# A change to a kernel

A Trainium2 kernel in raw Bass. Each change is traced through the code before it is run; then its result is given, and at the end why.

## The inputs

The reference program's inputs, by name, type and shape:

~~~text
x: float32 [6250, 256]
src: int32 [206250]
dst: int32 [206250]
edge_type_8: int32 [206250]
L0_gnn_weights: float32 [3, 8, 256, 256]
L0_gnn_roots: float32 [3, 256, 256]
L0_gnn_biases: float32 [3, 256]
L0_mix_ln1_g: float32 [256]
L0_mix_ln1_b: float32 [256]
L0_mix_Wx: float32 [256, 256]
L0_mix_bx: float32 [256]
L0_mix_Wq: float32 [32, 4]
L0_mix_Wk: float32 [32, 4]
L0_mix_Wv: float32 [32, 32]
L0_mix_Wo: float32 [256, 256]
L0_mix_bo: float32 [256]
L0_mix_ln2_g: float32 [256]
L0_mix_ln2_b: float32 [256]
L0_mix_W1: float32 [256, 1024]
L0_mix_b1: float32 [1024]
L0_mix_W2: float32 [1024, 256]
L0_mix_b2: float32 [256]
L0_ffn_router_w: float32 [8, 256]
L0_ffn_w1: float32 [8, 256, 256]
L0_ffn_b1: float32 [8, 256]
L0_ffn_w2: float32 [8, 256, 256]
L0_ffn_b2: float32 [8, 256]
~~~

## The kernel

This version passes the check below. Parts that the changes do not touch are left out, as marked.

~~~python
import numpy as np
import concourse.bass as bass
from concourse import mybir
from concourse.alu_op_type import AluOpType as ALU
from contextlib import ExitStack
FP32 = mybir.dt.float32
I32 = mybir.dt.int32
U32 = mybir.dt.uint32
ACT = mybir.ActivationFunctionType
AX = mybir.AxisListType
EPS = 1e-5
WIN = 125
# ... lines 13 to 20 left out
def gps_program(nc, t):
    nodes, D = t["x"].shape
# ... lines 23 to 54 left out
    with ExitStack() as ctx:
# ... lines 56 to 177 left out
        ps_tr = ps("ps_tr", [128, 512])
        ps_y = [ps(f"ps_y{i}", [128, 512]) for i in range(2)]
        ps_a = ps("ps_a", [128, 512])
        ps_b = ps("ps_b", [128, 512])
        ps_c = ps("ps_c", [128, 512])
# ... lines 183 to 215 left out
        y_done = sem("y_done")
        y_evac_act = sem("y_evac_act")
        y_evac_dve = sem("y_evac_dve")
# ... lines 219 to 242 left out
        qT_done = sem("qT_done")
        qT_ready = sem("qT_ready")
# ... lines 245 to 248 left out
        res_ready = sem("res_ready")
        res_stored = sem("res_stored")
        tanh_ready = sem("tanh_ready")
        t_ready = sem("t_ready")
        logits_done = sem("logits_done")
        lmax_ready = sem("lmax_ready")
        rexp_ready = sem("rexp_ready")
        comb_ready = sem("comb_ready")
        combT_done = sem("combT_done")
        combT_ready = sem("combT_ready")
        b2_done = sem("b2_done")
        up_done = sem("up_done")
        act_done = sem("act_done")
        down_done = sem("down_done")
        acc_done = sem("acc_done")
        out_stored = [sem(f"out_stored{i}") for i in range(2)]
        class Chain:
            def __init__(self, s, eng):
                self.s, self.eng, self.n = s, eng, 0
            def __call__(self, ins, base=0):
                self.n += 1
                ins.then_inc(self.s, 1)
                self.eng.wait_ge(self.s, base + self.n)
        EDGE_DMAS = (3 if full_blocks else 2) * 3 + 3
        N_MIX = 3 + 5 + 3 + 2 + 4 * 3 + 1
        def apart(eng):
            eng.sem_inc(waits_apart, 1)
        def stored_before(phase, turn, parity=0):
            whole = 32 if phase == 0 else 48
            earlier = (32 + 48 * (phase - 1)) * (NW // 2) if phase else 0
            return earlier + turn * whole + (4 * 16 * phase if parity else 0)
        S_CHAIN, P2_CHAIN, P3_CHAIN, R_CHAIN = 3, 15, 13, 9
        block = ctx.enter_context(nc.Block())
        def read_int(eng, at, top):
            ap = bounds[0:1, bass.ds(at, 1)] if not isinstance(at, int) else bounds[0:1, at:at + 1]
            return eng.value_load(ap, min_val=0, max_val=top)
        PREP_AT, ROWS_AT = 6, 7
        BOUNDS_AT = ROWS_AT + TB + 2
        LAST_TOP = (UNITS - 1) * NW
        MORE_TOP = 3 * NW * UNITS + 1
        def window(w):
            return (w, w % 2, w // 2)
        def products_before(phase, w):
            return w * 4 if phase == 0 else 4 * NW + ((phase - 1) * NW + w) * 5
        def dve_blocks_before(phase, w):
            return w if phase == 0 else NW + ((phase - 1) * NW + w) * 2
        def windows(eng, body, tail):
            last = None
            for w in range(NW):
                cur = window(w)
                body(cur, last)
# ... lines 300 to 306 stand in the diff
                sp.dma_start(x_bufs[i][:, :], t["x"][i * WIN:(i + 1) * WIN, :]).then_inc(x0_loaded[i], 16)
            sp.wait_ge(x0_loaded[3], 16)
            for b in range(4):
                sp.wait_ge(W0_loaded[b], 16 * K)
            sp.wait_ge(prep_zeroed, 1)
            for name, dst in (("src", prep_i), ("edge_type_8", prep_t), ("dst", prep_d)):
                a = t[name]
                v = dst[:, 0:TB * 128].rearrange("p (b f) -> p b f", f=128)
                if full_blocks:
                    sp.dma_start(v[:, 0:full_blocks, :], a[0:full_blocks * 128 * TILE]
                                 .rearrange("(b p f) -> p b f", p=128, f=TILE)).then_inc(edges_loaded, 16)
                sp.dma_start(v[0:last_rows, full_blocks, :],
                             a[full_blocks * 128 * TILE:full_tiles * TILE]
                             .rearrange("(p f) -> p f", f=TILE)).then_inc(edges_loaded, 16)
                sp.dma_start(v[last_rows:last_rows + 1, full_blocks, 0:rest],
                             a[full_tiles * TILE:edges].rearrange("(p f) -> p f", p=1)).then_inc(edges_loaded, 16)
            a = t["dst"]
            sp.dma_start(order_a[0:SP_, :], a.rearrange("(p f) -> p f", p=SP_)).then_inc(edges_loaded, 16)
            sp.dma_start(order_b[0:SP_ - 1, :], a[1:1 + (SP_ - 1) * ordC]
                         .rearrange("(p f) -> p f", p=SP_ - 1)).then_inc(edges_loaded, 16)
            sp.dma_start(order_b[SP_ - 1:SP_, 0:ordC - 1], a[1 + (SP_ - 1) * ordC:edges]
                         .rearrange("(p f) -> p f", p=1)).then_inc(edges_loaded, 16)
            for l in range(3):
                sp.dma_start(bias_bc[:, l, :], t["L0_gnn_biases"][l:l + 1, :].broadcast_to([WIN, D])
                              ).then_inc(gnn_bias_loaded, 16)
            sp.wait_ge(consts_made, 5)
            n_mix = 0
            def mix(dst, src):
                nonlocal n_mix
                n_mix += 1
                sp.dma_start(dst, src).then_inc(mix_loaded, 16)
            mix(root0, t["L0_gnn_roots"][0].rearrange("(k p) e -> p k e", p=128))
            mix(Wx[:, :, :], t["L0_mix_Wx"].rearrange("(k p) e -> p k e", p=128))
            mix(Wo[:, :, :], t["L0_mix_Wo"].rearrange("(k p) e -> p k e", p=128))
            for i, name in enumerate(("ln1_g", "ln1_b", "bx", "ln2_g", "ln2_b")):
                mix(vector_rows[i * K:(i + 1) * K, :], t["L0_mix_" + name].rearrange("(k p) -> k p", p=128))
            at = 5 * K + FJ
            mix(vector_rows[5 * K:at, :], t["L0_mix_b1"].rearrange("(j p) -> j p", p=128))
            mix(vector_rows[at:at + E * K, :], t["L0_ffn_b1"].rearrange("e (k p) -> (e k) p", p=128))
            mix(vector_rows[at + E * K:NV, :], t["L0_ffn_router_w"].rearrange("e (k p) -> (e k) p", p=128))
            mix(mix_bc[:, 0, :], t["L0_mix_bo"].unsqueeze(0).broadcast_to([WIN, D]))
            mix(mix_bc[:, 1, :], t["L0_mix_b2"].unsqueeze(0).broadcast_to([WIN, D]))
            for j in range(4):
                mix(Wqkv[j * DH:(j + 1) * DH, j * KR:(j + 1) * KR], t["L0_mix_Wq"])
                mix(Wqkv[j * DH:(j + 1) * DH, QK + j * KR:QK + (j + 1) * KR], t["L0_mix_Wk"])
                mix(Wqkv[j * DH:(j + 1) * DH, 2 * QK + j * DH:2 * QK + (j + 1) * DH], t["L0_mix_Wv"])
            mix(b2e[:, :], t["L0_ffn_b2"])
            assert n_mix == N_MIX
            sp.wait_ge(bounds_done, 1)
            passes = read_int(sp, PASSES, NW)
# ... lines 357 to 440 left out
        def _(act):
            def evac_y(phase, win, blocks):
                w, parity, turn = win
                T = w + phase * NW
                if 0 in blocks and not (phase == 0 and isinstance(w, int) and w < 2):
                    act.wait_ge(table_stored[parity], stored_before(phase, turn, parity))
                for b in blocks:
                    act.wait_ge(y_done, products_before(phase, w) + (ORDERS[phase].index(b) + 1))
                    nc.scalar.copy(y_stage[parity][:, b * 2 * D:(b + 1) * 2 * D],
                                   BANK[phase][b][0:WIN, 0:2 * D]).then_inc(y_evac_act, 1)
            def store_y(phase, win):
# ... lines 452 to 454 left out
                act.wait_ge(y_evac_dve, dve_blocks_before(phase, w + 1))
# ... lines 456 to 461 left out
            def evac_and_store(phase, win):
# ... lines 463 to 467 left out
                evac_y(phase, win, (0,))
                act.wait_ge(y_evac_act, (phase * NW + w) * 3 + 1)
                act.wait_ge(y_evac_dve, dve_blocks_before(phase, w) + 1)
                store(0, 4)
                if phase:
                    act.wait_ge(y_evac_dve, dve_blocks_before(phase, w) + 2)
                    act.dma_start(rows(base_dram[phase - 1], w), y_stage[parity][:, R * D:ROWS * D]
                                  ).then_inc(table_stored[parity], 16)
                evac_y(phase, win, (2,))
                act.wait_ge(y_evac_act, (phase * NW + w) * 3 + 2)
                store(4, 6)
                evac_y(phase, win, (3,))
# ... lines 480 to 483 left out
            def copy_hT(phase, win, function=ACT.Copy):
                w, parity, _ = win
                act.wait_ge(tr_done, w + ((phase - 1) * NW + 1))
                nc.scalar.activation(hT[parity][:, :, :], ps_tr[:, 0:K * WIN].rearrange("p (k n) -> p k n", k=K),
# ... lines 488 to 514 left out
            def phase0_tail(win):
                evac_y(0, win, (0, 2, 3))
# ... lines 517 to 528 left out
            def phase1(cur, prev):
# ... lines 530 to 541 left out
                for k in range(K):
                    last = nc.scalar.activation(xhatT[:, k, :], ps_a[:, k * WIN:(k + 1) * WIN], ACT.Identity,
                                                scale=cols[:, 0, k:k + 1], bias=cols[:, 1, k:k + 1])
                last.then_inc(xhatT_ready, 1)
                nc.scalar.copy(xnT[:, :, :], ps_a[:, K * WIN:2 * K * WIN].rearrange("p (k n) -> p k n", k=K)
                               ).then_inc(xnT_ready, 1)
                if prev:
                    evac_y(1, prev, (0,))
                if w < NW - 1:
                    projections(w)
                if prev:
                    evac_y(1, prev, (2, 3))
                    store_y(1, prev)
            def projections(w):
                act.wait_ge(xm_done, w + 1)
                for k in range(K):
                    last = nc.scalar.activation(xmT[:, k, :], ps_b[:, k * WIN:(k + 1) * WIN], ACT.Identity,
# ... lines 559 to 561 left out
                nc.scalar.copy(v_all[:, bass.ds(w, 1), 0:D].rearrange("p w (c d) -> p (w c) d", c=K),
                               ps_c[0:WIN, 0:K * BDW].rearrange("p (c d) -> p c d", c=K)[:, :, 2 * QK:BDW]
# ... lines 564 to 589 left out
            def phase2(cur, prev):
# ... lines 591 to 601 left out
                if prev:
                    evac_y(2, prev, (0,))
# ... lines 604 to 606 left out
                if prev:
                    evac_y(2, prev, (2, 3))
# ... lines 609 to 611 left out
            def take_q(w):
                act.wait_ge(qT_done, w + 1)
                nc.scalar.copy(qT[:, :], ps_a[0:HK, 0:WIN]).then_inc(qT_ready, 1)
            def xhat_transposed(win):
                act.wait_ge(mixT_done, win[0] + (NW + 1))
                for k in range(K):
                    last = nc.scalar.activation(xhatT[:, k, :], ps_a[:, k * WIN:(k + 1) * WIN], ACT.Identity,
                                                scale=cols[:, 3, k:k + 1], bias=cols[:, 4, k:k + 1])
                last.then_inc(xhatT_ready, 1)
            def gelus(win):
                w = win[0]
                for j in range(FJ):
                    if j % 4 == 0:
                        act.wait_ge(ff_done, w * 2 + (j // 4 + 1))
                    bank = (ps_b, ps_c)[j // 4]
# ... lines 627 to 666 left out
            def logits_exp(win):
                act.wait_ge(lmax_ready, win[0] + 1)
                nc.scalar.activation(probs[:, :], ps_a[0:WIN, 0:E], ACT.Exp, bias=small[:, 0:1],
                                     accum_out=small[:, 1:2]).then_inc(rexp_ready, 1)
            def gelus3(win, experts_of):
                w = win[0]
                for e in experts_of:
# ... lines 674 to 676 left out
                    for f in range(K):
                        last = nc.scalar.activation(gT[:, (e % GB) * K + f, :], ps_y[e % 2][:, f * WIN:(f + 1) * WIN],
                                                    ACT.Gelu, bias=b1e[:, e, f:f + 1])
                    last.then_inc(act_done, 1)
                    if e == 4:
                        act.wait_ge(combT_done, w + 1)
                        nc.scalar.copy(combT[:, :], ps_a[0:E, 256:256 + WIN]).then_inc(combT_ready, 1)
# ... lines 684 to 703 left out
        def _(dve):
            def evac_y(phase, win, block=None):
                w, parity, turn = win
                if block != 4:
                    if not (phase == 0 and w < 2):
                        dve.wait_ge(table_stored[parity], stored_before(phase, turn, parity))
                    dve.wait_ge(y_done, products_before(phase, w) + 1)
                    nc.vector.tensor_copy(y_stage[parity][:, 2 * D:4 * D], BANK[phase][1][0:WIN, 0:2 * D]).then_inc(y_evac_dve, 1)
                if phase and block != 1:
                    dve.wait_ge(y_done, products_before(phase, w) + 3)
                    nc.vector.tensor_tensor(y_stage[parity][:, R * D:ROWS * D], BANK[phase][4][0:WIN, 0:D],
                                            bias_bc[:, phase, :], ALU.add).then_inc(y_evac_dve, 1)
# ... lines 716 to 750 left out
            def units_before():
                dve.wait_ge(firsts_spread, 1)
                once(nc.vector.tensor_scalar(ends_cmp[:, :], ps_a[0:NW, 0:UNITS], thresholds[:, :], None, ALU.is_lt))
                once(nc.vector.tensor_reduce(bounds_f[:, 0:1], ends_cmp[:, :], axis=AX.X, op=ALU.add))
            def regular_case():
                dve.wait_ge(bounds_tr, 1)
                once(nc.vector.tensor_copy(row[:, 0, 0:NW + 1], ps_a[0:1, 0:NW + 1]))
# ... lines 758 to 815 left out
            def phase0(cur, prev):
# ... lines 817 to 827 left out
                if prev:
                    evac_y(0, prev)
# ... lines 830 to 837 left out
            windows(dve, phase0, lambda win: evac_y(0, win))
# ... lines 839 to 870 left out
                ahead = i < FIRST and w > 0
                onehots(onehot[i][:, :, :], WIN, nodes_next[(w - 1) % 2] if ahead else nodes_now[w % 2], col,
                        TILES).then_inc(onehot_ready, 1)
            def more_units(l, w):
                first = dve.snap(whole_number(start, LAST_TOP) + (STATIC - 1))
                with dve.Fori(first, dve.snap(first + read_int(dve, MORE + w, UNITS))) as pos:
                    n = whole_number(done, MORE_TOP)
                    col = dve.snap((pos % UNITS) * TILES)
                    for h in range(2):
                        dve.wait_ge(more_used[h], n)
                        apart(dve)
                        onehots(onehot_more[h][:, :, :], WIN, nodes_now[w % 2],
                                dve.snap(col + h * HALF), HALF).then_inc(more_ready[h], 1)
                    dve.reg_mov(done, dve.snap(n + 1))
            def summing(l, w):
                if l:
                    dve.wait_ge(base_loaded[w % 2], 16 * ((l - 1) * (NW // 2) + w // 2 + 1))
                dve.wait_ge(onehot_used, (l * NW + w + 1) * STATIC)
                if 1 <= l * NW + w <= 2 * NW:
                    dve.wait_ge(tr_done, l * NW + w)
                nc.vector.tensor_tensor(h_sum[:, :], ps_out[w % 2][0:WIN, 0:D],
                                        base_in[w % 2][:, :] if l else bias_bc[:, 0, :], ALU.add).then_inc(summed, 1)
            def layer_begun(l):
                dve.reg_mov(start, 0)
                set_nodes(0)
                for i in range(FIRST):
                    unit(l, 0, i)
            def layer(l, body, tail):
                def units(w):
                    def step(*which):
                        for i in which:
                            unit(l, w, i)
                            if i == STATIC - 1 and w + 1 < NW:
                                first_units(w + 1)
                    return step
                def first_units(w):
                    for i in range(FIRST):
                        unit(l, w, i)
                if l != 1:
                    layer_begun(l)
                for w in range(NW):
                    prev = window(w - 1) if w else None
                    if prev:
                        summing(l, w - 1)
                        set_nodes(w)
                    body(window(w), prev, units(w))
                summing(l, NW - 1)
                tail(window(NW - 1))
            def free_rest():
                with dve.Fori(0, frees_left) as _:
# ... lines 921 to 932 stand in the diff
                dve.wait_ge(qkv_done, w + 1)
                dve.wait_ge(v_copied, w + 1)
                nc.vector.tensor_copy(qk_all[:, w * K:(w + 1) * K, :],
                                      ps_c[0:WIN, 0:K * BDW].rearrange("p (c d) -> p c d", c=K)[:, :, 0:2 * QK]
                                      ).then_inc(qk_copied, 1)
            def phase1_tail(win):
                evac_y(1, win)
                free_rest()
                layer_begun(1)
                take_qk(win[0])
            nc.vector.memset(v_all[:, :, D:VW], 1.0)
            layer(0, phase1, phase1_tail)
            dve.wait_ge(qk_copied, NW)
            dve.wait_ge(v_copied, NW)
            q4 = qk_all[:, :, 0:QK].rearrange("p n (h r) -> p n h r", r=KR)
            qmax_b = qk_max[:, :, :].unsqueeze(3).broadcast_to([WIN, NW * K, 4, KR])
            once(nc.vector.tensor_reduce(qk_max[:, :, :], q4, axis=AX.X, op=ALU.max))
            nc.vector.tensor_tensor(q4, q4, qmax_b, ALU.subtract).then_inc(mid_dve, 1)
            k_by_col = qk_all[:, :, QK:2 * QK].rearrange("p (w c) j -> p c j w", c=K)
            nc.vector.tensor_reduce(kmax_part[:, :].rearrange("p (c j) -> p c j", c=K), k_by_col,
                                    axis=AX.X, op=ALU.max).then_inc(mid_ops, 1)
            dve.wait_ge(mid_pe, 1)
            once(nc.vector.tensor_reduce(kmax[:, :], ps_a[0:HK, 0:WIN], axis=AX.X, op=ALU.max))
            nc.vector.tensor_scalar(kdiag[:, :], ident[0:HK, 0:HK], kmax[:, :], None, ALU.mult).then_inc(mid_ops, 1)
            dve.wait_ge(mid_pe, 2)
            kb = ps_b[0:WIN, 0:HK].rearrange("p (c j) -> p c j", c=K)
            for c in range(K):
                last = nc.vector.tensor_tensor(
                    kexp[:, :, c * QK:(c + 1) * QK],
                    qk_all[:, :, QK:2 * QK].rearrange("p (w c) j -> p w c j", c=K)[:, :, c, :],
                    kb[:, c, :].unsqueeze(1).broadcast_to([WIN, NW, QK]), ALU.subtract)
            last.then_inc(mid_dve, 1)
            dve.wait_ge(mid_act, 1)
            once(nc.vector.tensor_reduce(qk_sum[:, :, :], q4, axis=AX.X, op=ALU.add))
            once(nc.vector.reciprocal(qk_sum[:, :, :], qk_sum[:, :, :]))
            nc.vector.tensor_tensor(q4, q4, qk_sum[:, :, :].unsqueeze(3).broadcast_to([WIN, NW * K, 4, KR]),
                                    ALU.mult).then_inc(mid_dve, 1)
            dve.wait_ge(mid_pe, 3)
            once(nc.vector.reciprocal(kv_recip[:, :], ps_c[0:HK, D:VW]))
            once(nc.vector.tensor_scalar(kv_scaled[:, :], ps_c[0:HK, 0:D], kv_recip[:, :], None, ALU.mult))
            nc.vector.tensor_tensor(kv[:, :], kv_scaled[:, :], head_mask[:, :], ALU.mult).then_inc(mid_ops, 1)
            dve.wait_ge(mid_pe, 4)
            nc.vector.tensor_copy(kvT[:, :, :], ps_a[:, 0:K * HK].rearrange("p (k j) -> p k j", k=K)).then_inc(mid_ops, 1)
            dve.wait_ge(mid_pe, 5)
# ... lines 977 to 988 stand in the diff
                    residual(prev)
            def attended(cur):
                w, parity, turn = cur
                done = w * P2_CHAIN + NW * S_CHAIN
                chain = Chain(dve_chain, dve)
                dve.wait_ge(xn_loaded[parity], turn * 16 + (16 + 16 * (NW // 2)))
                dve.wait_ge(x_loaded[parity], turn * 16 + 16)
                chain(nc.vector.tensor_tensor(fx[:, :], xn_in[parity][:, :], mix_bc[:, 0, :], ALU.add), done)
                dve.wait_ge(attn_done, w + 1)
                chain(nc.vector.tensor_tensor(fx[:, :], ps_a[0:WIN, 0:D], fx[:, :], ALU.add), done)
                chain(nc.vector.bn_stats(stats[:, :], fx[:, :]), done)
                apart(dve)
                chain(nc.vector.bn_aggr(mv[:, :], stats[:, :]), done)
                rsqrt(chain, done, mv[:, 1:2])
                nc.vector.tensor_scalar(xhat[:, :], fx[:, :], mv[:, 0:1], newton[:, 2:3],
                                        ALU.subtract, ALU.mult).then_inc(xhat_ready, 1)
                chain(nc.vector.scalar_tensor_tensor(out=r0[parity][:, :], in0=fx[:, :], scalar=0.5,
                                                     in1=x_in[parity][:, :], op0=ALU.add, op1=ALU.add), done)
                chain(nc.vector.tensor_tensor(r0[parity][:, :], r0[parity][:, :], mix_bc[:, 1, :], ALU.add), done)
                assert chain.n == P2_CHAIN, chain.n
            def residual(win):
                w, parity, _ = win
                if not (isinstance(w, int) and w == 0):
                    dve.wait_ge(res_stored, w * 16)
                dve.wait_ge(ffo_done, w + 1)
                nc.vector.tensor_tensor(res_win[:, :], ps_tr[0:WIN, D:2 * D], r0[parity][:, :], ALU.add).then_inc(res_ready, 1)
            def phase2_tail(win):
                evac_y(2, win)
                free_rest()
                attended(win)
                residual(window(win[0] - 1))
                residual(win)
            layer(1, phase2, phase2_tail)
            def layer_out(cur):
                w, parity, turn = cur
                done = w * P3_CHAIN + NW * (S_CHAIN + P2_CHAIN)
                chain = Chain(dve_chain, dve)
                dve.wait_ge(tanh_ready, w + 1)
                dve.wait_ge(xn_loaded[parity], turn * 16 + (16 + 2 * 16 * (NW // 2)))
                chain(nc.vector.scalar_tensor_tensor(out=fx[:, :], in0=h_sum[:, :], scalar=0.5,
                                                     in1=xn_in[parity][:, :], op0=ALU.mult, op1=ALU.add), done)
                chain(nc.vector.bn_stats(stats[:, :], fx[:, :]), done)
                apart(dve)
                chain(nc.vector.bn_aggr(mv[:, :], stats[:, :]), done)
                rsqrt(chain, done, mv[:, 1:2])
                nc.vector.tensor_scalar(xhat[:, :], fx[:, :], mv[:, 0:1], newton[:, 2:3],
                                        ALU.subtract, ALU.mult).then_inc(t_ready, 1)
                dve.wait_ge(t_ready, w + 1)
                if not (isinstance(w, int) and w < 2):
                    dve.wait_ge(out_stored[parity], turn * 16)
                chain(nc.vector.tensor_tensor(acc[parity][:, :], fx[:, :], xhat[:, :], ALU.add), done)
                return chain.n
            def largest_logit(win):
                dve.wait_ge(logits_done, win[0] + 1)
                nc.vector.tensor_reduce(small[:, 0:1], ps_a[0:WIN, 0:E], axis=AX.X, op=ALU.max,
# ... lines 1044 to 1066 left out
            def take(win, experts):
                w, parity, turn = win
                for e in experts:
                    if e % 2 == 0:
                        dve.wait_ge(down_done, w * E + (e + 2))
                    nc.vector.scalar_tensor_tensor(
                        out=acc[parity][:, :], in0=(ps_b, ps_c)[e // 2 % 2][0:WIN, e % 2 * D:(e % 2 + 1) * D],
# ... lines 1074 to 1076 left out
            def take_b2(win):
                w, parity, _ = win
                dve.wait_ge(b2_done, w + 1)
                nc.vector.tensor_tensor(acc[parity][:, :], acc[parity][:, :], ps_a[0:WIN, 0:D],
                                        ALU.add).then_inc(b2_taken, 1)
                dve.wait_ge(b2_taken, w + 1)
            def phase3(cur, prev, step):
                step(3)
                if prev:
                    assert layer_out(prev) == P3_CHAIN
                step(4, 5)
                if prev:
                    largest_logit(prev)
                    router(prev)
                    take(prev, range(0, 4))
                    take_b2(prev)
                step(6)
                if prev and cur[0] < NW - 1:
                    take(prev, range(4, E))
            def whole_block(win):
                largest_logit(win)
                router(win)
                sums(win)
            def sums(win):
                take(win, range(0, 4))
                take_b2(win)
                take(win, range(4, E))
            def phase3_tail(win):
                assert layer_out(win) == P3_CHAIN
                take(window(win[0] - 1), range(4, E))
                whole_block(win)
            layer(2, phase3, phase3_tail)
        @block.tensor
        def _(pe):
            pe.sem_inc(slots_free, RING)
            for h in range(2):
                pe.sem_inc(more_used[h], 1)
            pe.wait_ge(consts_made, 5)
            def transposed_rows(b):
                if b == 0:
                    pe.wait_ge(prep_ready, 1)
                else:
                    pe.wait_ge(prep_ev, 2 * b)
                for src, half in ((prep_f, 0), (prep_df, 1)):
                    nc.tensor.transpose(ps_out[half][:, 0:128], src[:, b * 128:(b + 1) * 128],
                                        ident[:, :]).then_inc(prep_tr, 1)
            def vectors_transposed():
                pe.wait_ge(mix_loaded, 16 * N_MIX)
                pe.wait_ge(prep_ev, 2 * TB)
                nc.tensor.transpose(ps_out[0][:, 0:NV], vector_rows[:, :], ident[0:NV, 0:NV]).then_inc(prep_tr, 1)
            def firsts_to_blocks():
                pe.wait_ge(prep_ev, 2 * TB)
                firsts = targets[0:1, 0:NT].rearrange("p (c j) -> p c j", j=TILES)[:, :, 0]
                nc.tensor.matmul(ps_a[0:NW, 0:UNITS], ones_row[0:1, 0:NW], firsts, start=True,
                                 stop=True).then_inc(firsts_spread, 1)
            def bounds_transposed():
                pe.wait_ge(prep_chain, 5)
                nc.tensor.matmul(ps_a[0:1, 0:NW], bounds_f[:, 0:1], ident[0:NW, 0:NW], start=True, stop=True)
                nc.tensor.matmul(ps_a[0:1, NW:NW + 1], order_cnt[:, 0:1], ones_col[:, :], start=True,
                                 stop=True).then_inc(bounds_tr, 1)
            def transform(phase, win, src):
                T = win[0] + phase * NW
                pe.wait_ge(hT_ready, T)
                for k in range(K):
                    last = nc.tensor.transpose(ps_tr[:, k * WIN:(k + 1) * WIN], src[:, k * 128:(k + 1) * 128],
                                               ident[0:WIN, 0:WIN])
                last.then_inc(tr_done, 1)
            def products(phase, win, blocks=None):
                w, parity, _ = win
                T = w + phase * NW
                pe.wait_ge(hT_ready, T + 1)
                for b in blocks or ORDERS[phase]:
                    if phase == 0 and b == 1 and w:
                        pe.wait_ge(y_evac_dve, w)
                    if phase == 0 and b != 1 and w:
                        pe.wait_ge(y_evac_act, (w - 1) * 3 + (0, 2, 3).index(b) + 1)
                    if phase and b == 1:
                        pe.wait_ge(y_evac_act, T * 3)
# ... lines 1155 to 1164 stand in the diff
                    for k in range(K):
                        last = nc.tensor.matmul(BANK[phase][b][0:WIN, 0:n], hT[parity][:, k, :],
                                                W[:, k, b * 2 * D:b * 2 * D + n], start=(k == 0), stop=(k == K - 1))
                    last.then_inc(y_done, 1)
            def phase0(cur, prev):
                w = cur[0]
                if ROWS_AT <= w < ROWS_AT + TB:
                    transposed_rows(w - ROWS_AT)
                if w == ROWS_AT + TB:
                    vectors_transposed()
                if w == BOUNDS_AT:
                    firsts_to_blocks()
                if w == BOUNDS_AT + 2:
                    bounds_transposed()
                products(0, cur)
            windows(pe, phase0, lambda win: None)
            start = pe.alloc_register("start_pe")
            done = pe.alloc_register("done_pe")
            pe.reg_mov(done, 1)
            passes = pe.snap(read_int(pe, PASSES, NW))
            landed = None
            def whole_number(reg, top):
                return pe.snap(reg, min_val=0, max_val=top)
            def add_tile(w, lhsT, slot, j, first=False, last=False):
                return nc.tensor.matmul(ps_out[w % 2][0:WIN, 0:D], lhsT,
                                        ring[:, bass.ds(slot + j * D, D)], start=first, stop=last)
            def unit(l, w, i):
                last = i == STATIC - 1
                if last:
                    pe.reg_mov(start, read_int(pe, LAST + w, LAST_TOP))
                k = (l * NW + w) * STATIC + i
                pos = pe.snap(whole_number(start, LAST_TOP) + (0 if last else i))
                slot = pe.snap((pos % RING) * (TILES * D))
                if i == 0 and l * NW + w >= 2:
                    pe.wait_ge(summed, l * NW + w - 1)
                pe.wait_ge(onehot_ready, k + (FIRST if i == 0 else 1))
                for j in range(TILES):
                    if j % HALF == 0:
                        pe.wait_ge(halves_ready, pos * (TILES // HALF) + landed + j // HALF)
                    mm = add_tile(w, onehot[i][:, j, :], slot, j, i == 0 and j == 0, last and j == TILES - 1)
                    if i and j == 0:
                        mm.then_inc(slots_free, 1)
                mm.then_inc(onehot_used, 1)
            def more_units(l, w):
                first = pe.snap(whole_number(start, LAST_TOP) + (STATIC - 1))
                with pe.Fori(first, pe.snap(first + read_int(pe, MORE + w, UNITS))) as pos:
                    n = whole_number(done, MORE_TOP)
                    slot = pe.snap((pos % RING) * (TILES * D))
                    for h in range(2):
                        pe.wait_ge(halves_ready, pos * (TILES // HALF) + landed + h)
                        pe.wait_ge(more_ready[h], n)
                        for j in range(HALF):
                            mm = add_tile(w, onehot_more[h][:, j, :], slot, h * HALF + j)
                            if h == 0 and j == 0:
                                mm.then_inc(slots_free, 1)
                        mm.then_inc(more_used[h], 1)
                    pe.reg_mov(done, pe.snap(n + 1))
            def layer_begun(l):
                nonlocal landed
                landed = pe.snap(passes * (l * CHUNKS * (TILES // HALF)) + 1)
                pe.reg_mov(start, 0)
            def layer(l, body, tail, done=0):
                if not done:
                    layer_begun(l)
                for w in range(NW):
                    body(window(w), window(w - 1) if w else None,
                         lambda i: unit(l, w, i) if w or i >= done else None)
                tail(window(NW - 1))
            def output_transposed(phase, win):
                pe.wait_ge(summed, (phase - 1) * NW + win[0] + 1)
                transform(phase, win, h_sum)
            pe.wait_ge(mix_loaded, 16 * N_MIX)
            pe.wait_ge(W_loaded, 16 * (K + 1))
            def phase1(cur, prev, unit):
                w = cur[0]
                for i in range(4):
                    unit(i)
                if prev:
                    output_transposed(1, prev)
                unit(4)
                pe.wait_ge(xhat_ready, w + 1)
                for k in range(K):
                    last = nc.tensor.transpose(ps_a[:, k * WIN:(k + 1) * WIN], xhat[:, k * 128:(k + 1) * 128],
                                               ident[0:WIN, 0:WIN])
                for k in range(K):
                    last = nc.tensor.transpose(ps_a[:, (K + k) * WIN:(K + k + 1) * WIN],
                                               xn_in[cur[1]][:, k * 128:(k + 1) * 128], ident[0:WIN, 0:WIN])
# ... lines 1252 to 1266 stand in the diff
                    products(1, prev, (2, 3))
                unit(6)
                if prev and w < NW - 1:
                    products(1, prev, (2, 3))
            def mixed(w):
                pe.wait_ge(xhatT_ready, w + 1)
                for m in range(K):
                    for k in range(K):
                        last = nc.tensor.matmul(ps_b[:, m * WIN:(m + 1) * WIN], Wx[:, k, m * 128:(m + 1) * 128],
                                                xhatT[:, k, :], start=(k == 0), stop=(k == K - 1))
                last.then_inc(xm_done, 1)
            def queries_keys_values(w):
                pe.wait_ge(xmT_ready, w + 1)
                if w:
                    pe.wait_ge(qk_copied, w)
                for c in range(K):
                    last = nc.tensor.matmul(ps_c[0:WIN, c * BDW:(c + 1) * BDW], xmT[:, c, :], Wqkv[:, :],
                                            start=True, stop=True)
                last.then_inc(qkv_done, 1)
            def phase1_tail(win):
                output_transposed(1, win)
                products(1, win)
                mixed(win[0])
                queries_keys_values(win[0])
            layer(0, phase1, phase1_tail)
            pe.wait_ge(mid_ops, 1)
            nc.tensor.transpose(ps_a[0:HK, 0:WIN], kmax_part[:, :], ident[0:WIN, 0:WIN]).then_inc(mid_pe, 1)
            pe.wait_ge(mid_ops, 2)
            nc.tensor.matmul(ps_b[0:WIN, 0:HK], ones_row[:, :], kdiag[:, :], start=True, stop=True).then_inc(mid_pe, 1)
            pe.wait_ge(mid_act, 2)
            layer_begun(1)
            for w in range(NW):
                if w == NW // 2:
                    unit(1, 0, 0)
                    unit(1, 0, 1)
                last = nc.tensor.matmul(ps_c[0:HK, 0:VW], kexp[:, w, :], v_all[:, w, :],
                                        start=(w == 0), stop=(w == NW - 1))
            last.then_inc(mid_pe, 1)
            unit(1, 0, 2)
            pe.wait_ge(mid_ops, 3)
            for k in range(K):
                last = nc.tensor.transpose(ps_a[:, k * HK:(k + 1) * HK], kv[:, k * 128:(k + 1) * 128],
                                           ident[0:HK, 0:HK])
            last.then_inc(mid_pe, 1)
            pe.wait_ge(mid_ops, 4)
            for k in range(K):
                last = nc.tensor.matmul(ps_b[0:HK, 0:D], kvT[:, k, :], Wo[:, k, :], start=(k == 0), stop=(k == K - 1))
            last.then_inc(mid_pe, 1)
            pe.wait_ge(mid_ops, 5)
            pe.wait_ge(W_loaded, 16 * (2 * K + 2))
            def xhat_transposed(win):
                pe.wait_ge(xhat_ready, win[0] + (NW + 1))
                for k in range(K):
                    last = nc.tensor.transpose(ps_a[:, k * WIN:(k + 1) * WIN], xhat[:, k * 128:(k + 1) * 128],
                                               ident[0:WIN, 0:WIN])
                last.then_inc(mixT_done, 1)
            def up_projection(win, half):
                if win[0] == 0 and half == 0:
                    pe.wait_ge(ff_loaded, 32)
                pe.wait_ge(xhatT_ready, win[0] + (NW + 1))
                bank = (ps_b, ps_c)[half]
                for j in range(4 * half, 4 * half + 4):
                    for k in range(K):
                        last = nc.tensor.matmul(bank[:, (j % 4) * WIN:(j % 4 + 1) * WIN],
                                                W1[:, k, j * 128:(j + 1) * 128], xhatT[:, k, :],
                                                start=(k == 0), stop=(k == K - 1))
                last.then_inc(ff_done, 1)
            def down_projection(win):
                w = win[0]
                if w:
                    pe.wait_ge(res_ready, w)
                for j in range(FJ):
                    pe.wait_ge(gelu_done, w * FJ + (j + 1))
                    last = nc.tensor.matmul(ps_tr[0:WIN, D:2 * D], gT[:, j, :], W2[:, j, :],
                                            start=(j == 0), stop=(j == FJ - 1))
                last.then_inc(ffo_done, 1)
            def phase2(cur, prev, unit):
                w = cur[0]
                unit(0)
                if prev:
                    xhat_transposed(prev)
                unit(1)
                unit(2)
                if prev and w < NW - 1:
                    up_projection(prev, 0)
                unit(3)
                if prev:
                    output_transposed(2, prev)
                if prev and w < NW - 1:
                    up_projection(prev, 1)
                unit(4)
                if w < NW - 1:
# ... lines 1359 to 1370 stand in the diff
                    products(2, prev, (2, 3))
                unit(6)
                if prev and w < NW - 1:
                    products(2, prev, (2, 3))
            def query_transposed(w):
                pe.wait_ge(q_ready, w + 1)
                nc.tensor.transpose(ps_a[0:HK, 0:WIN], q_cur[:, :], ident[0:WIN, 0:WIN]).then_inc(qT_done, 1)
            def attention(w):
                pe.wait_ge(qT_ready, w + 1)
                nc.tensor.matmul(ps_a[0:WIN, 0:D], qT[:, :], kvWo[:, :], start=True, stop=True).then_inc(attn_done, 1)
            def phase2_tail(win):
                prev = window(win[0] - 1)
                output_transposed(2, win)
                products(2, win)
                query_transposed(win[0])
                up_projection(prev, 0)
                up_projection(prev, 1)
                attention(win[0])
                down_projection(prev)
                xhat_transposed(win)
                up_projection(win, 0)
                up_projection(win, 1)
                down_projection(win)
            layer(1, phase2, phase2_tail, FIRST)
            def tokens_transposed(win):
                if win[0] == 0:
                    pe.wait_ge(moe_loaded, 16 * 2 * E)
                    pe.wait_ge(y_evac_act, 3 * 3 * NW)
                    pe.wait_ge(y_evac_dve, dve_blocks_before(3, 0))
                    pe.wait_ge(res_ready, NW)
                pe.wait_ge(t_ready, win[0] + 1)
                transform(3, win, xhat)
            def experts(win, part):
                w, parity, _ = win
                def logits():
                    pe.wait_ge(hT_ready, w + (3 * NW + 1))
                    for k in range(K):
                        last = nc.tensor.matmul(ps_a[0:WIN, 0:E], hT[parity][:, k, :], rwT[:, k, :],
                                                start=(k == 0), stop=(k == K - 1))
                    last.then_inc(logits_done, 1)
                def up(e):
                    if e >= 2:
                        pe.wait_ge(act_done, w * E + (e - 1))
                    for f in range(K):
                        for k in range(K):
                            last = nc.tensor.matmul(ps_y[e % 2][:, f * WIN:(f + 1) * WIN],
                                                    w1e[:, e, k, f * 128:(f + 1) * 128], hT[parity][:, k, :],
                                                    start=(k == 0), stop=(k == K - 1))
                    last.then_inc(up_done, 1)
                def down(e):
# ... lines 1421 to 1423 left out
                    for f in range(K):
                        last = nc.tensor.matmul((ps_b, ps_c)[e // 2 % 2][0:WIN, e % 2 * D:(e % 2 + 1) * D],
# ... lines 1426 to 1428 left out
                def weights_transposed():
                    pe.wait_ge(comb_ready, w + 1)
                    nc.tensor.transpose(ps_a[0:E, 256:256 + WIN], combine[:, :],
                                        ident[0:WIN, 0:WIN]).then_inc(combT_done, 1)
                def biases():
                    pe.wait_ge(combT_ready, w + 1)
                    nc.tensor.matmul(ps_a[0:WIN, 0:D], combT[:, :], b2e[:, :], start=True,
# ... lines 1436 to 1495 left out
~~~

## The check

Each version is built for the chip and then run in the instruction-level simulator with its race detector on. The run must end, and the outputs must be finite and agree with the reference within bounds. A version can fail by a data race, a semaphore race, a deadlock, NaN or inf, wrong values, a read of memory that it has not written, or a refusal by the build. The simulator fills memory that was never written with NaN and refuses most reads of bytes that still belong to an earlier tile. The race detector takes semaphore waits and drains, with what follows from them, as order. Queue order serves between TensorE's matmuls and transposes, except in the row-tile case below; on another engine it does not order a compute instruction's write after an earlier compute instruction's read, whatever the distance. It also counts as data races, when nothing orders them, two engines on one PSUM bank and 32-partition quadrant, reads included; two matmuls from different row tiles of one tiling mode into one bank and quadrant; and two Pool instructions in which different Q7 cores both read or both write the same 16 partitions, the cores being counted from each operand's start partition. A wait on an engine's compute instruction covers its earlier compute instructions. Most reads of SBUF or PSUM bytes last written under another tensor's name are refused, padding included.

## Change 1, to the kernel above

~~~diff
--- before.py
+++ after.py
@@ -300,7 +300,8 @@
                 last = cur
             tail(last)
         ORDERS = [(1, 0, 2, 3)] + [(1, 0, 4, 2, 3)] * 2
-        BANK = [(ps_y[0], ps_y[1], ps_b, ps_c)] + [(ps_y[0], ps_y[1], ps_y[0], ps_y[1], ps_y[1])] * 2
+        BANK = [(ps_y[0], ps_y[1], ps_b, ps_c)] + [(ps_y[0], ps_y[1], ps_y[0], ps_y[1], spare[:, D:2 * D])
+                                                   for spare in (ps_tr, ps_a)]
         @block.sync
         def _(sp):
             for i in range(1, 4):
@@ -921,12 +922,9 @@
                     dve.sem_inc(slots_free, 1)
             def phase1(cur, prev, step):
                 w = cur[0]
-                step(3, 4, 5)
-                if prev:
-                    evac_y(1, prev, 1)
-                step(6)
-                if prev:
-                    evac_y(1, prev, 4)
+                step(3, 4, 5, 6)
+                if prev:
+                    evac_y(1, prev)
                 if w < NW - 1:
                     take_qk(w)
             def take_qk(w):
@@ -977,12 +975,9 @@
             nc.vector.tensor_copy(kvWo[:, :], ps_b[0:HK, 0:D]).then_inc(mid_ops, 1)
             def phase2(cur, prev, step):
                 w, parity, turn = cur
-                step(3, 4, 5)
-                if prev:
-                    evac_y(2, prev, 1)
-                step(6)
-                if prev:
-                    evac_y(2, prev, 4)
+                step(3, 4, 5, 6)
+                if prev:
+                    evac_y(2, prev)
                 if w < NW - 1:
                     attended(cur)
                 if prev and w < NW - 1:
@@ -1155,10 +1150,8 @@
                         pe.wait_ge(y_evac_dve, dve_blocks_before(phase, w))
                     if phase and b == 2:
                         pe.wait_ge(y_evac_act, T * 3 + 1)
-                    if phase and b == 4:
+                    if phase and b == 3:
                         pe.wait_ge(y_evac_dve, dve_blocks_before(phase, w) + 1)
-                    if phase and b == 3:
-                        pe.wait_ge(y_evac_dve, dve_blocks_before(phase, w) + 2)
                     if phase == 0 and w == 0:
                         pe.wait_ge(W0_loaded[b], 16 * K)
                     n = 2 * D if b < 4 else D
@@ -1252,15 +1245,13 @@
                 last.then_inc(mixT_done, 1)
                 unit(5)
                 if prev:
-                    products(1, prev, (1, 0))
+                    products(1, prev, (1, 0, 4))
                 if w < NW - 1:
                     mixed(w)
                 more_units(0, w)
                 pe.wait_ge(xnT_ready, w + 1)
                 for k in range(K):
                     nc.tensor.matmul(ps_out[w % 2][0:WIN, 0:D], xnT[:, k, :], root0[:, k, :], start=False, stop=False)
-                if prev:
-                    products(1, prev, (4,))
                 if w < NW - 1:
                     queries_keys_values(w)
                 if w == NW - 1:
@@ -1359,12 +1350,10 @@
                     query_transposed(w)
                 unit(5)
                 if prev:
-                    products(2, prev, (1, 0))
+                    products(2, prev, (1, 0, 4))
                 if w < NW - 1:
                     attention(w)
                 more_units(1, w)
-                if prev:
-                    products(2, prev, (4,))
                 if prev and w < NW - 1:
                     down_projection(prev)
                 if w == NW - 1:
~~~

### Trace

1. The hunks, in the diff's order.
- `BANK`: block 4 moves from `ps_y[1]` to `ps_tr[:, D:2*D]` in phase 1 and to `ps_a[:, D:2*D]` in phase 2.
- Vector `phase1`: `step(3, 4, 5, 6)` is followed by one `evac_y(1, prev)`, so blocks 1 and 4 are evacuated after unit 6 (`y_evac_dve`).
- Vector `phase2`: the same for `evac_y(2, prev)`.
- `products`: block 4's wait on `y_evac_dve` +1 goes, and block 3 now waits for +1 instead of +2.
- TensorE `phase1`: block 4 is issued with blocks 1 and 0, before `mixed`, and the later call goes.
- TensorE `phase2`: block 4 is issued with blocks 1 and 0, before `attention(w)`, and the later call goes.

2. Are the new operands legal? `combT` uses columns `256:256 + WIN` and `W[:, k, ...]` steps 128 rows per `k`; the layout fits D = 256, K = 2. Block 4 is then `[0:125, 256:512]` of a 512-column fp32 bank. That is 256 fp32 in one 2 KiB bank, and the Vector engine reads it as one PSUM input beside `bias_bc` in SBUF. `spare[:, D:2*D]` is sliced again with `[0:WIN, 0:n]`, n = D = 256, in bounds. No new allocation is made. Nothing here refuses the build.

3. Do the counts still agree? The order is (1, 0, 4, 2, 3) as before, so block 4 is the third `y_done` of a window. The Vector side waits for `products_before(phase, w) + 3`, which matches. `evac_y` with `block=None` runs both branches, two `y_evac_dve` increments, block 1 then block 4. `dve_blocks_before` adds 2 per window, which also matches.

4. Is the relaxed wait for block 3 enough? Block 3 writes `ps_y[1]`, last used by block 1 of the same window. Block 1's evacuation is the first of the two, so `+ 1` covers it. Block 2 writes `ps_y[0]` after block 0, guarded by `y_evac_act, T * 3 + 1`. At the next window block 1 waits for `T * 3` and `dve_blocks_before(phase, w)`, covering all earlier reads. This closes.

5. Can moving the evacuation behind `step(6)` deadlock? For window w in phase 1, TensorE runs products (1, 0, 4) of w−1, `mixed`, `more_units`, the root matmuls and `queries_keys_values`. None of these waits for the current pair of `y_evac_dve` increments. At w = NW−1, `products(1, prev, (2, 3))` precedes `unit(6)`, and block 3 waits for +1. The Vector engine reaches that evacuation after preparing its own unit 6, which needs slots freed by earlier uses; the printed `more_units` waits on `more_used`, and TensorE's `more_units` comes before products (2, 3). At w = 1 through NW−2, products (2, 3) follow `unit(6)` on TensorE. The Vector `unit` head is left out, but no cycle appears in what is printed.

6. Phase 1, `ps_tr`. First suspicion: does block 4 collide with the Scalar engine's read of `ps_tr[:, 0:K * WIN]`? `products` waits `hT_ready, T + 1`, which follows that copy. Closed if `copy_hT` raises `hT_ready`, and its end is left out.

Second: does the next `transform` write `ps_tr` while the Vector engine still reads block 4? `output_transposed(1, w)` waits for `summed >= w + 1`. That increment comes from `summing(0, w)`, which the Vector engine issues after `evac_y(1, window w−1)`. For w = 1, `summed >= 2` follows the evacuation of window 0. A wait on a compute instruction covers its engine's earlier compute instructions, so it closes.

Third: the tail window's block 4 against phase 2. `output_transposed(2, 0)` waits for `summed >= NW + 1`, issued after `phase1_tail`'s `evac_y`. `down_projection` into `ps_tr` comes later still. Closed.

7. The accumulation flags. Block 4's first matmul has `start=(k == 0)`, clearing the bits of the bank's written quadrants. No accumulation group is open in `ps_tr` or `ps_a` at that point: the transposes are complete and `attention` is a single matmul. No sum is lost.

8. Phase 2, `ps_a`, middle trip, say w = 5 with prev = 4. TensorE issues, in order: `query_transposed(5)` into `ps_a[0:HK, 0:WIN]`, `unit(5)`, products 1 and 0, block 4 into `ps_a[0:125, 256:512]`, then `attention(5)`, which writes `ps_a[0:WIN, 0:D]`.

Is `attention(5)` ordered after the Vector read of block 4? Its only wait is `pe.wait_ge(qT_ready, w + 1)`, here 6. That is raised by the Scalar engine's `take_q`, which waits for `qT_done` and copies `ps_a` to `qT`. `take_q` needs nothing from the Vector engine.

The Vector side does `dve.wait_ge(y_done, products_before(phase, w) + 3)` and then reads `BANK[2][4]`, that is `ps_a`, columns 256 to 511, partitions 0 to 124. So that wait is met as soon as block 4 ends, when TensorE is free to write the same bank and quadrants. The columns are disjoint, but the Trainium skill's PSUM page states that a TensorE write and a Vector read of one bank × quadrant collide even at disjoint columns.

9. Does anything later in the chain order them in the other direction? The Vector engine waits for `attn_done, w + 1` only inside `attended(cur)`, after `evac_y(2, prev)` in program order, so the read does not follow that wait. No printed TensorE wait between block 4 and `attention(5)` names `y_evac_dve`; the removed scheme kept block 4 in `ps_y[1]`, so `attention` never needed one. Part of the Scalar `phase2` is left out, but `take_q` itself adds no such wait. The pair is unordered in every middle window where the Vector engine's `more_units` makes at most one trip; the `more_used` wait of a second trip follows `attention(w)`.

10. A second pair in the same bank: the Scalar `take_q` reads `ps_a[0:HK, 0:WIN]` after `query_transposed(5)`, while block 4 is written before TensorE waits for `qT_ready`. Block 4's wait `hT_ready` concerns `copy_hT(2, prev)`; whether `take_q` precedes that copy is in the left-out lines. `y_evac_act >= T * 3` concerns the earlier window. This pair is open on the printed lines but depends on that order.

11. The tail: `products(2, win)` is followed by `query_transposed(win[0])` into `ps_a`, waiting only for `q_ready`, while the Vector engine reads block 4. Its producer is not printed, so this one stays possible. By contrast, `xhat_transposed` waits for `xhat_ready`, raised by `attended` after `evac_y`, and closes.

12. Weighing. The counts, phase 1, the flags and the slot order close, and no deadlock is seen. The firmest fault is step 8: `attention(w)` writes `ps_a` with nothing ordering it after the Vector read of block 4 in the same bank and quadrants. The `take_q` pair may be met a little earlier and is of the same kind. Values would probably be right in simulation, since the columns are disjoint, so the forecast is that the race detector reports a PSUM bank conflict first.

Verdict before the run: it fails with a data race (chance of passing: 5 in 100).

### Result

The version failed with a data race.

~~~text
PsumBankConflict: PSUM bank conflict (core 0): Activation READ(ps_a) and the earlier PE WRITE(ps_a) both use PSUM bank 5, partitions 0-31, and nothing orders them: the earlier instruction is PE instruction #3583 and engine Activation is only synchronized with PE instructions through #3581.
Prior Instruction I-79596 :  PE Matmult out=[dt.float32@ps_a_set+256:[[512, 125], [1, 256]]] in=[dt.float32@W_set+4352:[[4608, 128], [1, 256]], dt.float32@hT0_set+128:[[256, 128], [1, 125]]] start_tensor_calc=False stop_tensor_calc=True tile_size=(128, 128) tile_position=(0, 0)  update:S[y_done]++1
Current Instruction I-21866 : ACT TensorCopy wait:S[qT_done]>=2 out=[dt.float32@qT_set:[[125, 32], [1, 125]]] in=[dt.float32@ps_a_set:[[512, 32], [1, 125]]]  update:S[qT_ready]++1
~~~

## Trying a fix

Step 10 found this pair: Activation's `take_q` read is synchronized through PE #3581, block 4's write is #3583, bank 5. Steps 8 and 11 name its siblings. Block 4 needs another bank: `ps_tr` follows `copy_hT`, leaving only both `down_projection(prev)` calls to wait for its evacuation.

~~~diff
--- before.py
+++ after.py
@@ -301,6 +301,5 @@
             tail(last)
         ORDERS = [(1, 0, 2, 3)] + [(1, 0, 4, 2, 3)] * 2
-        BANK = [(ps_y[0], ps_y[1], ps_b, ps_c)] + [(ps_y[0], ps_y[1], ps_y[0], ps_y[1], spare[:, D:2 * D])
-                                                   for spare in (ps_tr, ps_a)]
+        BANK = [(ps_y[0], ps_y[1], ps_b, ps_c)] + [(ps_y[0], ps_y[1], ps_y[0], ps_y[1], ps_tr[:, D:2 * D])] * 2
         @block.sync
         def _(sp):
@@ -1356,4 +1355,5 @@
                 more_units(1, w)
                 if prev and w < NW - 1:
+                    pe.wait_ge(y_evac_dve, dve_blocks_before(2, w))
                     down_projection(prev)
                 if w == NW - 1:
@@ -1376,4 +1376,5 @@
                 up_projection(prev, 1)
                 attention(win[0])
+                pe.wait_ge(y_evac_dve, dve_blocks_before(2, NW))
                 down_projection(prev)
                 xhat_transposed(win)
~~~

Block 4 leaves `ps_a`. In `ps_tr` it follows `copy_hT` through `hT_ready` and the earlier residual through `summed`; the two new waits hold `down_projection` until the Vector engine has read it. The new risk is a deadlock: the evacuation comes after `step(6)`, whose waits are partly left out. They likely need only units and `more_units` that TensorE has already issued. A second hidden race is less likely. Chance of passing: 85 in 100.

The patched version passed the check.

The run confirms the patched version in the simulator, not on a chip. Block 4 no longer shares `ps_a` with `take_q` and `attention`, so the patch cures the fault and keeps the merged evacuation and early issue. It gives up the overlap of `down_projection` with the Vector read of block 4. The two waits were not tested one by one. The forecast's view of the left-out waits of `step(6)` was a guess; no deadlock appeared. The order of block 4 after `copy_hT` also rests on left-out lines, since the instruction that raises `hT_ready` is not printed.

## Why change 1 failed

The rule, in the check and on the Trainium skill's PSUM page, is that two engines on one bank and quadrant need an order, even at disjoint columns.

Before change 1, block 4 stayed in `ps_y[1]`, away from the chain of `query_transposed`, `take_q` and `attention` in `ps_a`, and waits on `y_evac_dve` guarded that bank's reuse.

On a chip, an overlap of the two would do harm: the skill page reports PSUM_COLLISION, status 1004 and wrong reads.

The trace in hindsight. Step 10 named the reported pair but left it open on left-out Scalar lines; step 12 ranked another pair first, while allowing that this one may be met earlier. The message settles it. The pair of step 8 is unordered only in windows where the Vector engine's `more_units` makes at most one trip, and no run reported it. The patched version has neither pair, nor step 11's tail doubt, since block 4 leaves `ps_a`. Steps 5 and 6 rested partly on left-out lines; the patched version keeps that Vector order and phase 1's use of `ps_tr`, with no wait added to phase 1, and passed in the simulator. Step 6 had only phase 1's block 4 to clear against `down_projection` in `ps_tr`; phase 2 needs an order of its own there once its block 4 moves to that bank.

To carry over. When a matmul output moves into a PSUM bank that another chain uses, list every engine's reads and writes of that bank and its quadrants that may meet the new write or its evacuation, those issued before the write included. For each pair on two different engines, find what orders one access after the other, in whichever direction, disjoint columns included.
